# A change to a kernel

A Trainium2 kernel in raw Bass. Each change is traced through the code before it is run; then its result is given, and at the end why.

## The inputs

The reference program's inputs, by name, type and shape:

~~~text
x: float32 [12500, 256]
src: int32 [200000]
dst: int32 [200000]
L0_gnn_W: float32 [256, 256]
L0_gnn_att_src: float32 [4, 64]
L0_gnn_att_dst: float32 [4, 64]
L0_gnn_bias: float32 [256]
L0_gnn_ln_gamma: float32 [256]
L0_gnn_ln_beta: float32 [256]
L0_mix_w_norm1: float32 [256]
L0_mix_w_qkv: float32 [256, 768]
L0_mix_w_out: float32 [256, 256]
L0_mix_b_out: float32 [256]
L0_mix_w_norm2: float32 [256]
L0_ffn_gamma: float32 [256]
L0_ffn_beta: float32 [256]
L0_ffn_Wr: float32 [256, 8]
L0_ffn_br: float32 [8]
L0_ffn_W1: float32 [8, 256, 512]
L0_ffn_b1: float32 [8, 512]
L0_ffn_W2: float32 [8, 512, 256]
L0_ffn_b2: float32 [8, 256]
~~~

## The kernel

This version passes the check below. Parts that the changes do not touch are left out, as marked.

~~~python
from contextlib import ExitStack, contextmanager
import concourse.bass as bass
from concourse import mybir
P = 128
N = 12500
D = 256
E = 200000
TILES = (N + P - 1) // P
TAIL = N - (TILES - 1) * P
NP = TILES * P
GH = 4
GF = D // GH
MH = 8
MF = D // MH
C = D // P
# ... lines 16 to 31 left out
EXPERTS = 8
# ... lines 33 to 49 left out
    def sb(name, shape, dt=F32):
        return ctx.enter_context(nc.sbuf_tensor(name, shape, dt))
# ... lines 52 to 56 left out
    s.mixed = nc.dram_tensor("mixed", [NP, D], F32).ap()
    s.ffn_in = nc.dram_tensor("ffn_in", [NP, D], F32).ap()
# ... lines 59 to 62 left out
    s.sums = s.big[:, :].rearrange("p (t d) -> p t d", d=ROW)
# ... lines 64 to 68 left out
    s.ident = sb("ident", [P, P])
# ... lines 70 to 76 left out
    before = nc.snapshot_sems()
# ... lines 78 to 80 left out
def in_step(eng, steps, lag, count, head, ring):
    assert max(lag) <= head and (count - head) % ring == 0
    for n in range(head):
        for k, step in enumerate(steps):
            if n - lag[k] >= 0:
                step(n - lag[k], (n - lag[k]) % ring, (n - lag[k]) // ring)
    with eng.Fori(0, (count - head) // ring) as i:
        for m in range(ring):
            for k, step in enumerate(steps):
                off = head + m - lag[k]
                step(i * ring + off, off % ring, i + off // ring)
    for n in range(count, count + max(lag)):
        for k, step in enumerate(steps):
            if n - lag[k] < count:
                step(n - lag[k], (n - lag[k]) % ring, (n - lag[k]) // ring)
def from_item(eng, sem, n, first, value):
    if not isinstance(n, int) or n >= first:
        eng.wait_ge(sem, value)
# ... lines 99 to 112 left out
        def sb(name, shape, dt=F32):
            return ctx.enter_context(nc.sbuf_tensor(name, shape, dt))
        def psum(name, shape):
            return ctx.enter_context(nc.psum_tensor(name, shape, F32))
        def sem(name):
            return nc.alloc_semaphore(name=name)
# ... lines 119 to 150 left out
        ps_t = psum("ps_t", [P, 2, 512])
# ... lines 152 to 306 left out
                def normalise(t, u):
                    v.tensor_scalar(r[:, u, :], s.x_tiles[:, bass.ds(t, 1), :].rearrange("p t d -> p (t d)"),
                                    r_scale[:, bass.ds(t, 1)], r_bias[:, bass.ds(t, 1)], ALU.mult, ALU.add).then_inc(r_ready, 1)
# ... lines 310 to 407 left out
def check_inputs(nc, s, dst):
    with ExitStack() as ctx:
        def sb(name, shape, dt=F32):
            return ctx.enter_context(nc.sbuf_tensor(name, shape, dt))
# ... lines 412 to 421 left out
        with nc.Block() as block:
            @block.sync
            def _(sp):
                rows = EPART - 1
# ... lines 426 to 457 left out
        def sb(name, shape, dt=F32):
            return ctx.enter_context(nc.sbuf_tensor(name, shape, dt))
        def sem(name):
            return nc.alloc_semaphore(name=name)
# ... lines 462 to 464 left out
        before = sb("j_before", [P, P])
# ... lines 466 to 571 left out
def shift_by_target(nc, s, plan):
    with ExitStack() as ctx:
        def sb(name, shape, dt=F32):
            return ctx.enter_context(nc.sbuf_tensor(name, shape, dt))
        def sem(name):
            return nc.alloc_semaphore(name=name)
        pairs = sb("l_pairs", [P, G, 2], I32)
        rows = sb("l_rows", [P, G, ROW])
# ... lines 580 to 588 left out
        ps_wide = ctx.enter_context(nc.psum_tensor("l_ps_wide", [P, G, 512], F32))
# ... lines 590 to 596 left out
        with nc.Block() as block:
# ... lines 598 to 615 left out
            def _(pe):
                with pe.If(faulty(pe, s, 1) != 0):
                    with pe.Fori(0, GROUPS) as n:
# ... lines 619 to 621 left out
                        for k in range(G):
                            for h in range(GH):
                                mm = pe.matmul(ps_wide[:, k, h * P:(h + 1) * P], wide[:, k, h, :], s.ident[:, :], start=True, stop=True)
# ... lines 625 to 662 left out
def plan_groups(nc, s, plan):
    with ExitStack() as ctx:
        def sb(name, shape, dt=F32):
            return ctx.enter_context(nc.sbuf_tensor(name, shape, dt))
        def sem(name):
            return nc.alloc_semaphore(name=name)
# ... lines 669 to 676 left out
        after = sb("after", [P, GROUPS])
# ... lines 678 to 683 left out
        ps = [ctx.enter_context(nc.psum_tensor(f"plan_ps{j}", [P, 512], F32)) for j in range(4)]
# ... lines 685 to 697 left out
        with nc.Block() as block:
# ... lines 699 to 705 left out
            def _(pe):
                pe.transpose(ps[0][0:1, 0:P], s.first_edge[:, :], s.ident[:, :]).then_inc(turned, 1)
                pe.wait_ge(step, 8)
                for j, row in enumerate((bounds, ahead, ends)):
                    mm = pe.matmul(ps[1][:, j:j + 1], row[0:1, :], s.ones[0:1, 0:1], start=True, stop=True)
                mm.then_inc(columned, 1)
# ... lines 712 to 776 left out
def attend_edges(nc, s, plan):
    with ExitStack() as ctx:
        def sb(name, shape, dt=F32):
            return ctx.enter_context(nc.sbuf_tensor(name, shape, dt))
        def sem(name):
            return nc.alloc_semaphore(name=name)
        pairs = sb("pairs", [P, RING, G, 2], I32)
        rows = sb("rows", [P, RING, G * ROW])
# ... lines 785 to 792 left out
        ps_hot = ctx.enter_context(nc.psum_tensor("ps_hot", [P, 2, 512], F32))
        ps_tgt = ctx.enter_context(nc.psum_tensor("ps_tgt", [P, 2, 512], F32))
        ps_sum = ctx.enter_context(nc.psum_tensor("ps_sum", [P, 2, 512], F32))
# ... lines 796 to 815 left out
        with nc.Block() as block:
            @block.sync
            def _(sp):
                def load(n, j):
                    first = sp.value_load(plan.edge0[0:1, bass.ds(n, 1)], min_val=0, max_val=E)
                    sp.dma_start(pairs[:, j, :, :], s.edges[bass.ds(first, SPAN), :].rearrange("(p g) k -> p g k", p=P))\
                      .then_inc(pairs_in[j], 16)
# ... lines 823 to 833 left out
            def _(g):
# ... lines 835 to 839 left out
                with g.Fori(0, LOOPS) as i:
                    for j in range(RING):
                        g.wait_ge(pairs_in[j], 16 * i + 16)
                        g.sem_inc(pairs_seen, 1)
# ... lines 844 to 850 left out
            def _(v):
# ... lines 852 to 861 left out
                def score(n, j, turn):
                    v.wait_ge(rows_in[j], turn * (16 * G) + 16 * G)
                    v.wait_ge(tgt_psum, n + 1)
                    v.tensor_tensor(e1[:, j % 2, :, :], rows4[:, j, :, D:ROW], target(j)[:, :, 0:GH], ALU.add).then_inc(scored, 1)
# ... lines 866 to 875 left out
                def weigh(n, j, turn):
                    v.wait_ge(w_ready, n + 1)
                    m = msg[:, j % 4, :, :]
                    for k in range(G):
                        mm = v.tensor_tensor(m[:, k, 0:D].rearrange("p (h f) -> p h f", h=GH),
                                             rows4[:, j, k, 0:D].rearrange("p (h f) -> p h f", h=GH),
                                             m[:, k, D:ROW].unsqueeze(2).to_broadcast([P, GH, GF]), ALU.mult)
                    mm.then_inc(msg_ready, 1)
# ... lines 884 to 891 left out
            def _(act):
                def copy_hotT(n, j, turn):
                    act.wait_ge(hotT_psum, n + 1)
                    act.activation(hotT[:, j % 2, :, :], ps_hot[:, j % 2, 0:G * P].rearrange("p (g n) -> p g n", g=G),
                                   ACT.Copy).then_inc(hotT_ready, 1)
# ... lines 897 to 906 left out
            def _(pe):
                def turn_hot(n, j, turn):
                    pe.wait_ge(hot_ready, n + 1)
                    for k in range(G):
                        mm = pe.transpose(ps_hot[:, j % 2, k * P:(k + 1) * P], hot[:, j, k, :], s.ident[:, :])
                    mm.then_inc(hotT_psum, 1)
                def target_scores(n, j, turn):
# ... lines 914 to 916 left out
                    for k in range(G):
                        mm = pe.matmul(ps_tgt[:, j % 2, k * 2 * GH:(k + 1) * 2 * GH], hotT[:, j % 2, k, :],
                                       s.shift[:, bass.ds(w, 1), :].rearrange("p t k -> p (t k)"), start=True, stop=True)
                    mm.then_inc(tgt_psum, 1)
                def sum_group(n, j, turn):
                    pe.wait_ge(msg_ready, n + 1)
                    for k in range(G):
                        mm = pe.matmul(ps_sum[:, j % 2, 0:ROW], hot[:, j, k, :], msg[:, j % 4, k, :],
                                       start=(k == 0), stop=(k == G - 1))
                    mm.then_inc(sum_psum, 1)
                in_groups(pe, [turn_hot, target_scores, sum_group], [0, 1, 4])
def combine(nc, s, x, gat_bias, w_out, b_out):
    with ExitStack() as ctx:
        def sb(name, shape, dt=F32):
            return ctx.enter_context(nc.sbuf_tensor(name, shape, dt))
        def psum(name):
            return ctx.enter_context(nc.psum_tensor(name, [P, 2, 512], F32))
        def sem(name):
            return nc.alloc_semaphore(name=name)
        h_row = sb("h_row", [P, 4, ROW])
        q_in = sb("q_in", [P, 4, D])
        x_row = sb("x_row", [P, 4, D])
# ... lines 939 to 951 left out
        hh = sb("hh", [P, 4, D])
# ... lines 953 to 956 left out
        loaded = [sem(f"d_loaded{u}") for u in range(4)]
# ... lines 958 to 974 left out
        stored = [sem(f"d_stored{u}") for u in range(4)]
        with nc.Block() as block:
            @block.sync
            def _(sp):
# ... lines 979 to 981 left out
                def load(t, j, turn):
                    count = TAIL if isinstance(t, int) and t == TILES - 1 else P
                    for used in (own_weighed, xn_ready, attended):
                        from_item(sp, used, t, 4, t - 3)
                    sp.dma_start(h_row[:, j, :], s.node_rows[bass.ds(t * P, P), :]).then_inc(loaded[j], 16)
                    sp.dma_start(q_in[:, j, :], s.queries[bass.ds(t * P, P), :]).then_inc(loaded[j], 16)
                    sp.dma_start(x_row[0:count, j, :], x[bass.ds(t * P, count), :]).then_inc(loaded[j], 16)
                in_step(sp, [load], [0], TILES - 1, 5, 4)
                load(TILES - 1, (TILES - 1) % 4, (TILES - 1) // 4)
            def in_tiles(eng, steps, lag):
                in_step(eng, steps, lag, TILES, 6, 4)
            @block.gpsimd
            def _(g):
                g.wait_ge(w_in, 48)
                def add_biases(t, j, turn):
                    g.wait_ge(xn_ready, t + 1)
                    from_item(g, total_ready, t, 4, t - 3)
                    from_item(g, hh_ready, t, 4, t - 3)
                    g.tensor_tensor(xn_bias[:, j, :], xn[:, j, :], bias_b[:, :], ALU.add).then_inc(xn_biased, 1)
                    g.tensor_tensor(xn_bout[:, j, :], xn[:, j, :], bout_b[:, :], ALU.add).then_inc(xn_bouted, 1)
                in_tiles(g, [add_biases], [0])
            @block.scalar
            def _(act):
                act.wait_ge(self_step, 4)
                act.activation(self_w[:, :, :], self_t[:, :, :], ACT.Exp).then_inc(self_exp, 1)
                def normalise(t, j, turn):
                    act.wait_ge(loaded[j], turn * 48 + 48)
                    from_item(act, xn_bouted, t, 4, t - 3)
                    act.activation(xn[:, j, :], x_row[:, j, :], ACT.Identity, bias=s.ln_bias[:, bass.ds(t, 1)],
                                   scale=s.ln_scale[:, bass.ds(t, 1)]).then_inc(xn_ready, 1)
                def copy_headsT(t, j, turn):
                    act.wait_ge(headsT_psum, t + 1)
                    from_item(act, out_psum, t, 2, t - 1)
                    act.activation(headsT[:, j % 2, :, :], ps_at[:, j % 2, 0:D].rearrange("p (c n) -> p c n", c=C),
                                   ACT.Copy).then_inc(headsT_ready, 1)
                def store(t, j, turn):
                    act.wait_ge(hh_ready, t + 1)
                    act.dma_start(s.mixed[bass.ds(t * P, P), :], hh[:, j, :]).then_inc(stored[j], 16)
                in_tiles(act, [normalise, copy_headsT, store], [0, 1, 2])
                for j in range(4):
                    act.wait_ge(stored[j], 16 * len(range(j, TILES, 4)))
            @block.tensor
            def _(pe):
                pe.wait_ge(w_in, 48)
                def attend(t, j, turn):
                    pe.wait_ge(loaded[j], turn * 48 + 48)
                    from_item(pe, heads_ready, t, 2, t - 1)
                    for c in range(C):
                        mm = pe.matmul(ps_a[:, j % 2, c * (P + 4):(c + 1) * (P + 4)], q_in[:, j, c * P:(c + 1) * P], s.kv[:, c, :],
                                       start=True, stop=True)
                    mm.then_inc(attended, 1)
                def turn_heads(t, j, turn):
                    pe.wait_ge(heads_ready, t + 1)
                    from_item(pe, headsT_ready, t, 2, t - 1)
                    for c in range(C):
                        mm = pe.transpose(ps_at[:, j % 2, c * P:(c + 1) * P], heads[:, j % 2, c * P:(c + 1) * P], s.ident[:, :])
                    mm.then_inc(headsT_psum, 1)
                def project_out(t, j, turn):
                    pe.wait_ge(headsT_ready, t + 1)
                    from_item(pe, hh_ready, t, 2, t - 1)
                    for c in range(C):
                        mm = pe.matmul(ps_o[:, j % 2, 0:D], headsT[:, j % 2, c, :], wo[:, c, :], start=(c == 0), stop=(c == C - 1))
                    mm.then_inc(out_psum, 1)
                in_tiles(pe, [attend, turn_heads, project_out], [0, 1, 2])
            @block.vector
            def _(v):
# ... lines 1048 to 1055 left out
                v.tensor_tensor(self_t[:, :, :], self_w[:, :, :], s.sums[:, :, D:ROW], ALU.add).then_inc(self_step, 1)
# ... lines 1057 to 1059 left out
                def total(t):
                    return flat(s.sums, t, slice(0, D))
# ... lines 1062 to 1074 left out
                def divide(t, j, turn):
                    v.wait_ge(z_inverted, t + 1)
                    from_item(v, headsT_psum, t, 2, t - 1)
                    for c in range(C):
                        mm = v.tensor_tensor(heads[:, j % 2, c * P:(c + 1) * P].rearrange("p (j m) -> p j m", j=4),
                                             att(j)[:, c, 0:P].rearrange("p (j m) -> p j m", j=4),
                                             z[:, 1, j % 2, 4 * c:4 * c + 4].unsqueeze(2).to_broadcast([P, 4, MF]), ALU.mult)
                    mm.then_inc(heads_ready, 1)
                def weigh_own(t, j, turn):
                    v.wait_ge(loaded[j], turn * 48 + 48)
# ... lines 1085 to 1095 left out
                def gat_stats(t, j, turn):
                    v.wait_ge(total_ready, t + 1)
                    v.bn_stats(flat(s.gat_stats, t, slice(0, 6)), total(t)).then_inc(s.gat_stat, 1)
                def add_xn(t, j, turn):
                    v.wait_ge(out_psum, t + 1)
                    v.wait_ge(xn_bouted, t + 1)
                    from_item(v, stored[j], t, 4, turn * 16)
                    from_item(v, s.mix_stat, t, 4, t - 3)
                    v.tensor_tensor(hh[:, j, :], ps_o[:, j % 2, 0:D], xn_bout[:, j, :], ALU.add).then_inc(hh_ready, 1)
                def mix_stats(t, j, turn):
                    v.wait_ge(hh_ready, t + 1)
                    v.bn_stats(flat(s.mix_stats, t, slice(0, 6)), hh[:, j, :]).then_inc(s.mix_stat, 1)
                in_tiles(v, [divisor, weigh_own, inverse, add_own, divide, divide_own, add_xn, add_bias, mix_stats, gat_stats],
                         [0, 0, 0, 1, 0, 1, 2, 1, 2, 1])
def join(nc, s, x, gamma, beta, w_norm2):
    with ExitStack() as ctx:
        def sb(name, shape, dt=F32):
# ... lines 1113 to 1120 stand in the diff
        a_gat = sb("a_gat", [P, TILES])
        b_gat = sb("b_gat", [P, TILES])
        a_mix = sb("a_mix", [P, TILES])
        root = sb("e_root", [P, 2, TILES])
# ... lines 1125 to 1137 stand in the diff
        root_in = sem("e_root_in")
        rooted = sem("e_rooted")
        scales_ready = sem("e_scales_ready")
        yl_ready = sem("e_yl_ready")
# ... lines 1142 to 1149 stand in the diff
            @block.sync
            def _(sp):
# ... lines 1152 to 1191 stand in the diff
                v.tensor_tensor(tmp[:, :], mean[:, :], mean[:, :], ALU.mult).then_inc(chain, 1)
                v.wait_ge(chain, 1)
                v.scalar_tensor_tensor(root[:, 1, :], var[:, :], 1e-6, tmp[:, :], ALU.add, ALU.add).then_inc(root_in, 1)
                v.wait_ge(root_in, 1)
                mean_and_variance(v, s.gat_stats, mean[:, :], var[:, :], tmp[:, :], gat_agg)
                v.tensor_scalar(root[:, 0, :], var[:, :], 1e-5, None, ALU.add).then_inc(root_in, 1)
                v.wait_ge(rooted, 2)
                v.reciprocal(a_mix[:, :], root[:, 1, :]).then_inc(scales_ready, 1)
                v.reciprocal(a_gat[:, :], root[:, 0, :]).then_inc(scales_ready, 1)
# ... lines 1201 to 1223 stand in the diff
    part = table[(slice(None), bass.ds(t, 1)) + cols]
    return part.rearrange("p t d -> p (t d)") if len(part.shape) == 3 else part
def route(nc, s, gamma, beta, Wr, br):
    with ExitStack() as ctx:
        def sb(name, shape, dt=F32):
            return ctx.enter_context(nc.sbuf_tensor(name, shape, dt))
        def psum(name):
            return ctx.enter_context(nc.psum_tensor(name, [P, 2, 512], F32))
        def sem(name):
            return nc.alloc_semaphore(name=name)
        TE = [P, TILES, EXPERTS]
        a_in = sb("a_in", [P, TILES])
        b_in = sb("b_in", [P, TILES])
        root = sb("f_root", [P, TILES])
        tmp = sb("f_tmp", [P, TILES])
        gamma_b = sb("f_gamma_b", [P, D])
# ... lines 1240 to 1248 stand in the diff
        picked = [sb("picked0", TE), sb("picked1", TE)]
        work = sb("f_work", TE)
        work2 = sb("f_work2", TE)
        taken = sb("taken", TE)
        totals = sb("totals", TE)
# ... lines 1254 to 1261 left out
        tiles_i = sb("tiles_i", [P, EXPERTS], I32)
        tiles_f = sb("tiles_f", [P, EXPERTS])
        tile_end = sb("tile_end", [P, EXPERTS])
        tile_start = sb("tile_start", [P, EXPERTS])
# ... lines 1266 to 1268 left out
        ps_t = psum("f_ps_t")
        ps_l = psum("f_ps_l")
# ... lines 1271 to 1277 left out
        scales = sem("f_scales")
        centred_ready = sem("f_centred_ready")
        scaled_ready = sem("f_scaled_ready")
        rows_ready = sem("f_rows_ready")
        rowsT_psum = sem("f_rowsT_psum")
# ... lines 1283 to 1296 stand in the diff
                sp.dma_start(gamma_b[:, :], gamma.partition_broadcast(P)).then_inc(w_in, 16)
# ... lines 1298 to 1311 stand in the diff
                       allow_small_or_imprecise_dtypes=True).then_inc(consts, 1)
                g.iota(tile_id[:, :], [[1, EX_TILES]], base=0, channel_multiplier=0,
                       allow_small_or_imprecise_dtypes=True).then_inc(consts, 1)
                g.memset(zeros[:, :], 0.0).then_inc(consts, 1)
                g.memset(owner[:, 0, :], 0.0).then_inc(consts, 1)
# ... lines 1317 to 1319 left out
                                base=0, pattern=[[1, P]], channel_multiplier=-1).then_inc(consts, 1)
            @block.scalar
            def _(act):
                act.wait_ge(root_in, 1)
                act.activation(root[:, :], tmp[:, :], ACT.Sqrt).then_inc(rooted, 1)
# ... lines 1325 to 1360 stand in the diff
                    part = taken[:, k * HALF:(k + 1) * HALF, :].rearrange("p t e -> p (t e)")
                    pe.matmul(ps_rank[:, k, 0:HALF * EXPERTS], earlier[:, :], part, start=True, stop=True)
                    mm = pe.matmul(ps_tot[:, k, 0:HALF * EXPERTS], s.ones[:, :], part, start=True, stop=True)
                mm.then_inc(ranked, 1)
            @block.vector
            def _(v):
# ... lines 1367 to 1374 left out
                v.tensor_scalar(tmp[:, :], b_in[:, :], 1e-5, None, ALU.add).then_inc(root_in, 1)
                v.wait_ge(rooted, 2)
                v.reciprocal(b_in[:, :], root[:, :]).then_inc(chain, 1)
                v.wait_ge(chain, 4)
                v.tensor_tensor(a_in[:, :], a_in[:, :], b_in[:, :], ALU.mult).then_inc(scales, 1)
# ... lines 1380 to 1395 stand in the diff
                def done(ins):
                    n[0] += 1
                    ins.then_inc(step, 1)
                    v.wait_ge(step, n[0])
                def over_experts(a):
                    return a.unsqueeze(2).to_broadcast(TE)
                for k, table in enumerate((logits, work)):
                    done(v.tensor_reduce(best[:, k, :], table[:, :, :], AX.X, ALU.max))
                    done(v.tensor_tensor(work2[:, :, :], table[:, :, :], over_experts(best[:, k, :]), ALU.is_ge))
                    done(v.scalar_tensor_tensor(place[:, :, :], work2[:, :, :], -float(EXPERTS), lane[:, :, :], ALU.mult, ALU.add))
                    done(v.tensor_reduce(lowest[:, k, :], place[:, :, :], AX.X, ALU.min))
                    done(v.tensor_tensor(picked[k][:, :, :], place[:, :, :], over_experts(lowest[:, k, :]), ALU.is_equal))
                    if k == 0:
                        done(v.tensor_scalar(work2[:, :, :], picked[0][:, :, :], -1.0, 1.0, ALU.mult, ALU.add))
                        done(v.tensor_tensor(place[:, :, :], logits[:, :, :], work2[:, :, :], ALU.mult))
# ... lines 1411 to 1420 left out
                for k in range(2):
                    done(v.tensor_copy(totals[:, k * HALF:(k + 1) * HALF, :], ps_tot[:, k, 0:HALF * EXPERTS].rearrange(halves, e=EXPERTS)))
                for e in range(EXPERTS):
# ... lines 1424 to 1427 left out
                done(v.tensor_tensor_scan(tile_end[:, :], tiles_f[:, :], zeros[:, 0:EXPERTS], 0.0, ALU.add, ALU.add))
                done(v.tensor_tensor(tile_start[:, :], tile_end[:, :], tiles_f[:, :], ALU.subtract))
                done(v.tensor_tensor(place[:, :, :], running[:, :, :], totals[:, :, :], ALU.subtract))
                for k in range(2):
                    part = slice(k * HALF, (k + 1) * HALF)
                    done(v.tensor_tensor(work[:, part, :], place[:, part, :], ps_rank[:, k, 0:HALF * EXPERTS].rearrange(halves, e=EXPERTS), ALU.add))
# ... lines 1434 to 1438 left out
                for e in range(EXPERTS):
                    done(v.scalar_tensor_tensor(owner[:, 1 - e % 2, :], tile_id[:, :], tile_end[0:1, e:e + 1], owner[:, e % 2, :], ALU.is_ge, ALU.add))
                done(v.tensor_scalar(s.expert_of[:, :], owner[:, EXPERTS % 2, :], float(EXPERTS - 1), None, ALU.min))
def scatter_rows(nc, s):
    with ExitStack() as ctx:
        rows = ctx.enter_context(nc.sbuf_tensor("g_rows", [P, 4, D], F32))
        index = ctx.enter_context(nc.sbuf_tensor("g_index", [P, 4, 2], I32))
        loaded = [nc.alloc_semaphore(name=f"g_loaded{j}") for j in range(4)]
        scattered = [[nc.alloc_semaphore(name=f"g_scattered{j}_{k}") for k in range(2)] for j in range(4)]
        indexed = nc.alloc_semaphore(name="g_indexed")
        with nc.Block() as block:
            @block.sync
            def _(sp):
                def load(t, j, turn):
                    row = fixed(sp, t * P)
                    times = fixed(sp, turn * 16)
                    for k in range(2):
                        from_item(sp, scattered[j][k], t, 4, times)
                    sp.dma_start(rows[:, j, :], s.ffn_in[bass.ds(row, P), :]).then_inc(loaded[j], 16)
                in_step(sp, [load], [0], TILES, 6, 4)
            @block.gpsimd
            def _(g):
                def scatter(t, j, turn, count=P):
                    g.wait_ge(loaded[j], turn * 16 + 16)
                    g.sem_inc(s.wait_seen, 1)
                    g.tensor_copy(index[:, j, :], s.slot[:, :, bass.ds(t, 1)].rearrange("p k t -> p (k t)")).then_inc(indexed, 1)
                    g.wait_ge(indexed, t + 1)
                    g.sem_inc(s.wait_seen, 1)
                    for k in range(2):
                        g.indirect_dma_start(s.expert_in, bass.IndirectOffsetOnAxis(ap=index[0:count, j, k:k + 1], axis=0),
                                             rows[0:count, j, :], None).then_inc(scattered[j][k], 16)
                def scatter_or_tail(t, j, turn):
                    scatter(t, j, turn, TAIL if isinstance(t, int) and t == TILES - 1 else P)
                in_step(g, [scatter_or_tail], [0], TILES - 1, 5, 4)
# ... lines 1473 to 1476 left out
def run_experts(nc, s, W1, b1, W2, b2):
    with ExitStack() as ctx:
        def sb(name, shape, dt=F32):
            return ctx.enter_context(nc.sbuf_tensor(name, shape, dt))
        def psum(name):
            return ctx.enter_context(nc.psum_tensor(name, [P, 2, 512], F32))
        def sem(name):
            return nc.alloc_semaphore(name=name)
        w1 = sb("w1", [P, EXPERTS, C * HID])
        w2 = sb("w2", [P, EXPERTS, HC * D])
        b1T = sb("b1T", [P, EXPERTS * HC])
        b2_b = sb("b2_b", [P, EXPERTS, D])
        rows = sb("x_rows", [P, EX_RING, D])
        rowsT = sb("x_rowsT", [P, 2, C, P])
# ... lines 1491 to 1493 left out
        ps_t = psum("x_ps_t")
# ... lines 1495 to 1497 left out
        loaded = [sem(f"x_loaded{j}") for j in range(EX_RING)]
        stored = [sem(f"x_stored{j}") for j in range(EX_RING)]
        rowsT_psum = sem("x_rowsT_psum")
        rowsT_ready = sem("x_rowsT_ready")
# ... lines 1502 to 1506 left out
        def in_tiles(eng, steps, lag):
            in_step(eng, steps, lag, EX_TILES, EX_HEAD, EX_RING)
        def expert(eng, n):
            return eng.value_load(s.expert_of[0:1, bass.ds(n, 1)], min_val=0, max_val=EXPERTS - 1)
        with nc.Block() as block:
            @block.sync
            def _(sp):
                for e in range(EXPERTS):
# ... lines 1515 to 1519 left out
                def load(n, j, turn):
                    row = fixed(sp, n * P)
                    from_item(sp, rowsT_psum, n, EX_RING, n - EX_RING + 1)
                    sp.dma_start(rows[:, j, :], s.expert_in[bass.ds(row, P), :]).then_inc(loaded[j], 16)
                def store(n, j, turn):
                    row = fixed(sp, n * P)
                    sp.wait_ge(out_ready, n + 1)
                    sp.dma_start(s.expert_out[bass.ds(row, P), :], outs[:, j, :]).then_inc(stored[j], 16)
                in_tiles(sp, [load, store], [0, EX_HEAD])
                for j in range(EX_RING):
                    sp.wait_ge(stored[j], 16 * (EX_TILES // EX_RING))
            WEIGHTS = 16 * (EXPERTS * (2 + HC) + 1)
            @block.tensor
            def _(pe):
                pe.wait_ge(w_in, WEIGHTS)
                def turn_rows(n, j, turn):
                    pe.wait_ge(loaded[j], turn * 16 + 16)
                    from_item(pe, rowsT_ready, n, 2, n - 1)
                    for c in range(C):
                        mm = pe.transpose(ps_t[:, j % 2, c * P:(c + 1) * P], rows[:, j, c * P:(c + 1) * P], s.ident[:, :])
                    mm.then_inc(rowsT_psum, 1)
                def up(n, j, turn):
                    pe.wait_ge(w1_ready, n + 1)
                    pe.wait_ge(rowsT_ready, n + 1)
                    from_item(pe, act_ready, n, 2, n - 1)
                    for k in range(HC):
                        for c in range(C):
                            a = c * HID + k * P
                            mm = pe.matmul(ps_hT[:, j % 2, k * P:(k + 1) * P], w1_now[:, j % 2, a:a + P], rowsT[:, j % 2, c, :],
                                           start=(c == 0), stop=(c == C - 1))
                    mm.then_inc(hT_psum, 1)
                def down(n, j, turn):
# ... lines 1552 to 1554 left out
                    for c in range(HC):
                        mm = pe.matmul(ps_out[:, j % 2, 0:D], actT[:, j % 2, c, :],
                                       w2[:, bass.ds(e, 1), c * D:(c + 1) * D].rearrange("p e n -> p (e n)"),
                                       start=(c == 0), stop=(c == HC - 1))
                    mm.then_inc(out_psum, 1)
                in_tiles(pe, [turn_rows, down, up], [0, 3, 1])
            @block.scalar
            def _(act):
                act.wait_ge(w_in, WEIGHTS)
                def gelu(n, j, turn):
                    e = expert(act, n)
                    act.wait_ge(hT_psum, n + 1)
                    for c in range(HC):
                        ins = act.activation(actT[:, j % 2, c, :], ps_hT[:, j % 2, c * P:(c + 1) * P], ACT.Gelu,
                                             bias=b1T[:, bass.ds(e * HC + c, 1)])
# ... lines 1570 to 1572 left out
            def _(v):
                v.wait_ge(w_in, WEIGHTS)
                def copy_rowsT(n, j, turn):
                    v.wait_ge(rowsT_psum, n + 1)
                    v.tensor_copy(rowsT[:, j % 2, :, :], ps_t[:, j % 2, 0:D].rearrange("p (c n) -> p c n", c=C)).then_inc(rowsT_ready, 1)
                def add_bias(n, j, turn):
# ... lines 1579 to 1581 left out
                    v.tensor_tensor(outs[:, j, :], ps_out[:, j % 2, 0:D], flat(b2_b, e, slice(0, D)), ALU.add).then_inc(out_ready, 1)
# ... lines 1583 to 1587 left out
def finish(nc, s, out):
    with ExitStack() as ctx:
        def sb(name, shape, dt=F32):
            return ctx.enter_context(nc.sbuf_tensor(name, shape, dt))
        def sem(name):
            return nc.alloc_semaphore(name=name)
        rows = sb("k_rows", [P, 4, 2 * D])
# ... lines 1595 to 1601 left out
        stored = [sem(f"k_stored{j}") for j in range(4)]
        with nc.Block() as block:
            @block.gpsimd
            def _(g):
                def gather(t, j, turn):
                    count = TAIL if isinstance(t, int) and t == TILES - 1 else P
# ... lines 1608 to 1610 left out
                    g.sem_inc(s.wait_seen, 1)
                    for k in range(2):
                        g.indirect_dma_start(rows[0:count, j, k * D:(k + 1) * D], None, s.expert_out,
                                             bass.IndirectOffsetOnAxis(ap=index[0:count, j, k:k + 1], axis=0)).then_inc(gathered[j], 16)
# ... lines 1615 to 1617 left out
            def _(v):
                def first(t, j, turn):
                    from_item(v, summed, t, 2, t - 1)
                    v.wait_ge(gathered[j], turn * 32 + 32)
                    v.scalar_tensor_tensor(part[:, j % 2, :], rows[:, j, 0:D], s.weight[:, 0, bass.ds(t, 1)],
                                           flat(s.sums, t, slice(0, D)), ALU.mult, ALU.add).then_inc(halfway, 1)
# ... lines 1624 to 1630 left out
            def _(sp):
                def store(t, j, turn):
                    count = TAIL if isinstance(t, int) and t == TILES - 1 else P
                    row = fixed(sp, t * P)
                    sp.wait_ge(summed, t + 1)
                    sp.dma_start(out[bass.ds(row, count), :], result[0:count, j, :]).then_inc(stored[j], 16)
                in_step(sp, [store], [0], TILES - 1, 5, 4)
                store(TILES - 1, (TILES - 1) % 4, (TILES - 1) // 4)
                for j in range(4):
                    sp.wait_ge(stored[j], 16 * len(range(j, TILES, 4)))
class Plan:
    pass
def program(nc, x, src, dst, W, att_src, att_dst, gat_bias, ln_gamma, ln_beta, w_norm1, w_qkv, w_out, b_out, w_norm2,
            gamma, beta, Wr, br, W1, b1, W2, b2, out):
    with ExitStack() as ctx:
        def sb(name, shape, dt=F32):
            return ctx.enter_context(nc.sbuf_tensor(name, shape, dt))
# ... lines 1648 to 1669 left out
        with stage(nc), ExitStack() as stats_ctx:
            s.gat_stats = stats_ctx.enter_context(nc.sbuf_tensor("gat_stats", [P, TILES, 6], F32))
# ... lines 1672 to 1699 left out
~~~

## The check

Each version is built for the chip and then run in the instruction-level simulator with its race detector on. The run must end, and the outputs must be finite and agree with the reference within bounds. A version can fail by a data race, a semaphore race, a deadlock, NaN or inf, wrong values, a read of memory that it has not written, or a refusal by the build. The simulator fills memory that was never written with NaN and refuses most reads of bytes that still belong to an earlier tile. The race detector takes semaphore waits and drains, with what follows from them, as order. Queue order serves between TensorE's matmuls and transposes, except in the row-tile case below; on another engine it does not order a compute instruction's write after an earlier compute instruction's read, whatever the distance. It also counts as data races, when nothing orders them, two engines on one PSUM bank and 32-partition quadrant, reads included; two matmuls from different row tiles of one tiling mode into one bank and quadrant; and two Pool instructions in which different Q7 cores both read or both write the same 16 partitions, the cores being counted from each operand's start partition. A wait on an engine's compute instruction covers its earlier compute instructions. Most reads of SBUF or PSUM bytes last written under another tensor's name are refused, padding included.

## Change 1, to the kernel above

~~~diff
--- before.py
+++ after.py
@@ -1113,8 +1113,8 @@
             return ctx.enter_context(nc.sbuf_tensor(name, shape, dt))
         def sem(name):
             return nc.alloc_semaphore(name=name)
-        x_row = sb("e_x_row", [P, 2, D])
-        hh = sb("e_hh", [P, 2, D])
+        x_row = sb("e_x_row", [P, 4, D])
+        hh = sb("e_hh", [P, 4, D])
         mean = sb("e_mean", [P, TILES])
         var = sb("e_var", [P, TILES])
         tmp = sb("e_tmp", [P, TILES])
@@ -1125,13 +1125,13 @@
         gamma_b = sb("gamma_b", [P, D])
         beta_b = sb("beta_b", [P, D])
         w2_b = sb("w2_b", [P, D])
-        yl = sb("yl", [P, 2, D])
-        hr = sb("hr", [P, 2, D])
-        hw = sb("hw", [P, 2, D])
-        both = sb("both", [P, 2, D])
-        g1 = sb("g1", [P, 3, D])
+        yl = sb("yl", [P, 4, D])
+        hr = sb("hr", [P, 4, D])
+        hw = sb("hw", [P, 4, D])
+        both = sb("both", [P, 4, D])
+        g = sb("e_g", [P, 3, 4, D])
         w_in = sem("e_w_in")
-        loaded = [sem(f"e_loaded{u}") for u in range(2)]
+        loaded = [sem(f"e_loaded{u}") for u in range(4)]
         gat_agg = sem("e_gat_agg")
         mix_agg = sem("e_mix_agg")
         chain = sem("e_chain")
@@ -1142,8 +1142,10 @@
         hr_ready = sem("e_hr_ready")
         hw_ready = sem("e_hw_ready")
         both_ready = sem("e_both_ready")
-        g_step = sem("e_g_step")
-        tile_done = sem("e_tile_done")
+        scaled = sem("e_scaled")
+        biased = sem("e_biased")
+        relu_added = sem("e_relu_added")
+        state_ready = sem("e_state_ready")
         stat = sem("e_stat")
         stat_agg = sem("e_stat_agg")
         with nc.Block() as block:
@@ -1152,40 +1154,43 @@
                 sp.dma_start(gamma_b[:, :], gamma.partition_broadcast(P)).then_inc(w_in, 16)
                 sp.dma_start(beta_b[:, :], beta.partition_broadcast(P)).then_inc(w_in, 16)
                 sp.dma_start(w2_b[:, :], w_norm2.partition_broadcast(P)).then_inc(w_in, 16)
-                sp.sem_inc(tile_done, 2)
-                def load(t, u, rows):
-                    sp.wait_ge(tile_done, t + 1)
-                    sp.dma_start(hh[:, u, :], s.mixed[bass.ds(t * P, P), :]).then_inc(loaded[u], 16)
-                    sp.dma_start(x_row[0:rows, u, :], x[bass.ds(t * P, rows), :]).then_inc(loaded[u], 16)
-                with sp.Fori(0, TILES - 3, 2) as t0:
-                    load(t0, 0, P)
-                    load(t0 + 1, 1, P)
-                load(TILES - 2, 0, P)
-                load(TILES - 1, 1, TAIL)
+                def load(t, j, turn):
+                    count = TAIL if isinstance(t, int) and t == TILES - 1 else P
+                    for used in (both_ready, relu_added):
+                        from_item(sp, used, t, 4, t - 3)
+                    sp.dma_start(hh[:, j, :], s.mixed[bass.ds(t * P, P), :]).then_inc(loaded[j], 16)
+                    sp.dma_start(x_row[0:count, j, :], x[bass.ds(t * P, count), :]).then_inc(loaded[j], 16)
+                in_step(sp, [load], [0], TILES - 1, 5, 4)
+                load(TILES - 1, (TILES - 1) % 4, (TILES - 1) // 4)
+            def in_tiles(eng, steps, lag):
+                in_step(eng, steps, lag, TILES, 6, 4)
             @block.gpsimd
             def _(g):
                 g.wait_ge(w_in, 48)
-                with g.Fori(0, TILES - 1, 2) as t0:
-                    for u in range(2):
-                        t = t0 + u
-                        g.wait_ge(hr_ready, t + 1)
-                        g.tensor_tensor(hw[:, u, :], hr[:, u, :], w2_b[:, :], ALU.mult).then_inc(hw_ready, 1)
-                        g.wait_ge(hw_ready, t + 1)
-                        g.tensor_tensor(both[:, u, :], hw[:, u, :], hh[:, u, :], ALU.add).then_inc(both_ready, 1)
+                def weigh(t, j, turn):
+                    g.wait_ge(hr_ready, t + 1)
+                    from_item(g, both_ready, t, 4, t - 3)
+                    g.tensor_tensor(hw[:, j, :], hr[:, j, :], w2_b[:, :], ALU.mult).then_inc(hw_ready, 1)
+                def add_hh(t, j, turn):
+                    g.wait_ge(hw_ready, t + 1)
+                    from_item(g, state_ready, t, 4, t - 3)
+                    g.tensor_tensor(both[:, j, :], hw[:, j, :], hh[:, j, :], ALU.add).then_inc(both_ready, 1)
+                in_tiles(g, [weigh, add_hh], [0, 1])
             @block.scalar
             def _(act):
                 act.wait_ge(root_in, 2)
                 act.activation(root[:, 0, :], root[:, 0, :], ACT.Sqrt).then_inc(rooted, 1)
                 act.activation(root[:, 1, :], root[:, 1, :], ACT.Sqrt).then_inc(rooted, 1)
                 act.wait_ge(scales_ready, 3)
-                with act.Fori(0, TILES - 1, 2) as t0:
-                    for u in range(2):
-                        t = t0 + u
-                        act.wait_ge(tile_done, t + 1)
-                        act.activation(yl[:, u, :], s.sums[:, bass.ds(t, 1), 0:D].rearrange("p t d -> p (t d)"), ACT.Identity,
-                                       bias=b_gat[:, bass.ds(t, 1)], scale=a_gat[:, bass.ds(t, 1)]).then_inc(yl_ready, 1)
-                        act.wait_ge(loaded[u], 16 * t0 + 32)
-                        act.activation(hr[:, u, :], hh[:, u, :], ACT.Copy, scale=a_mix[:, bass.ds(t, 1)]).then_inc(hr_ready, 1)
+                def normalise(t, j, turn):
+                    from_item(act, scaled, t, 4, t - 3)
+                    act.activation(yl[:, j, :], flat(s.sums, t, slice(0, D)), ACT.Identity,
+                                   bias=b_gat[:, bass.ds(t, 1)], scale=a_gat[:, bass.ds(t, 1)]).then_inc(yl_ready, 1)
+                def divide(t, j, turn):
+                    act.wait_ge(loaded[j], turn * 32 + 32)
+                    from_item(act, hw_ready, t, 4, t - 3)
+                    act.activation(hr[:, j, :], hh[:, j, :], ACT.Copy, scale=a_mix[:, bass.ds(t, 1)]).then_inc(hr_ready, 1)
+                in_tiles(act, [normalise, divide], [0, 0])
             @block.vector
             def _(v):
                 mean_and_variance(v, s.mix_stats, mean[:, :], var[:, :], tmp[:, :], mix_agg)
@@ -1201,23 +1206,27 @@
                 v.wait_ge(scales_ready, 2)
                 v.scalar_tensor_tensor(b_gat[:, :], mean[:, :], -1.0, a_gat[:, :], ALU.mult, ALU.mult).then_inc(scales_ready, 1)
                 v.wait_ge(w_in, 48)
-                with v.Fori(0, TILES - 1, 2) as t0:
-                    for u in range(2):
-                        t = t0 + u
-                        state = s.sums[:, bass.ds(t, 1), 0:D].rearrange("p t d -> p (t d)")
-                        v.wait_ge(yl_ready, t + 1)
-                        v.tensor_tensor(g1[:, 0, :], yl[:, u, :], gamma_b[:, :], ALU.mult).then_inc(g_step, 1)
-                        v.wait_ge(g_step, 4 * t + 1)
-                        v.tensor_tensor(g1[:, 1, :], g1[:, 0, :], beta_b[:, :], ALU.add).then_inc(g_step, 1)
-                        v.wait_ge(g_step, 4 * t + 2)
-                        v.wait_ge(loaded[u], 16 * t0 + 32)
-                        v.scalar_tensor_tensor(g1[:, 2, :], g1[:, 1, :], 0.0, x_row[:, u, :], ALU.max, ALU.add).then_inc(g_step, 1)
-                        v.wait_ge(g_step, 4 * t + 3)
-                        v.wait_ge(both_ready, t + 1)
-                        v.tensor_tensor(state, g1[:, 2, :], both[:, u, :], ALU.add).then_inc(g_step, 1)
-                        v.wait_ge(g_step, 4 * t + 4)
-                        v.sem_inc(tile_done, 1)
-                        v.bn_stats(s.gat_stats[:, bass.ds(t, 1), :].rearrange("p t k -> p (t k)"), state).then_inc(stat, 1)
+                def scale(t, j, turn):
+                    v.wait_ge(yl_ready, t + 1)
+                    from_item(v, biased, t, 4, t - 3)
+                    v.tensor_tensor(g[:, 0, j, :], yl[:, j, :], gamma_b[:, :], ALU.mult).then_inc(scaled, 1)
+                def bias(t, j, turn):
+                    v.wait_ge(scaled, t + 1)
+                    from_item(v, relu_added, t, 4, t - 3)
+                    v.tensor_tensor(g[:, 1, j, :], g[:, 0, j, :], beta_b[:, :], ALU.add).then_inc(biased, 1)
+                def relu_add(t, j, turn):
+                    v.wait_ge(biased, t + 1)
+                    v.wait_ge(loaded[j], turn * 32 + 32)
+                    from_item(v, state_ready, t, 4, t - 3)
+                    v.scalar_tensor_tensor(g[:, 2, j, :], g[:, 1, j, :], 0.0, x_row[:, j, :], ALU.max, ALU.add).then_inc(relu_added, 1)
+                def add_both(t, j, turn):
+                    v.wait_ge(relu_added, t + 1)
+                    v.wait_ge(both_ready, t + 1)
+                    v.tensor_tensor(flat(s.sums, t, slice(0, D)), g[:, 2, j, :], both[:, j, :], ALU.add).then_inc(state_ready, 1)
+                def statistics(t, j, turn):
+                    v.wait_ge(state_ready, t + 1)
+                    v.bn_stats(flat(s.gat_stats, t, slice(0, 6)), flat(s.sums, t, slice(0, D))).then_inc(stat, 1)
+                in_tiles(v, [scale, add_both, bias, statistics, relu_add], [0, 2, 0, 2, 1])
                 v.wait_ge(stat, TILES)
                 mean_and_variance(v, s.gat_stats, s.state_mean[:, :], s.state_var[:, :], tmp[:, :], stat_agg)
 def flat(table, t, *cols):
@@ -1240,9 +1249,9 @@
         beta_b = sb("f_beta_b", [P, D])
         wr = sb("wr", [P, C, EXPERTS])
         br_b = sb("br_b", [P, EXPERTS])
-        centred = sb("centred", [P, 2, D])
-        scaled = sb("scaled", [P, 2, D])
-        rows = sb("f_rows", [P, 2, D])
+        centred = sb("centred", [P, 4, D])
+        scaled = sb("scaled", [P, 4, D])
+        rows = sb("f_rows", [P, 4, D])
         rowsT = sb("f_rowsT", [P, 2, C, P])
         logits = sb("logits", TE)
         lane = sb("lane", TE)
@@ -1283,14 +1292,15 @@
         rowsT_ready = sem("f_rowsT_ready")
         logit_psum = sem("f_logit_psum")
         logit_ready = sem("f_logit_ready")
-        row_free = sem("f_row_free")
-        stored = [sem(f"f_stored{u}") for u in range(2)]
+        stored = [sem(f"f_stored{u}") for u in range(4)]
         gap_ready = sem("f_gap_ready")
         odds_ready = sem("f_odds_ready")
         taken_ready = sem("f_taken_ready")
         ranked = sem("f_ranked")
         step = sem("f_step")
         HALF = TILES // 2
+        def in_tiles(eng, steps, lag):
+            in_step(eng, steps, lag, TILES, 6, 4)
         with nc.Block() as block:
             @block.sync
             def _(sp):
@@ -1298,14 +1308,12 @@
                 sp.dma_start(beta_b[:, :], beta.partition_broadcast(P)).then_inc(w_in, 16)
                 sp.dma_start(br_b[:, :], br.partition_broadcast(P)).then_inc(w_in, 16)
                 sp.dma_start(wr[:, :, :], Wr.rearrange("(c p) e -> p c e", p=P)).then_inc(w_in, 16)
-                sp.sem_inc(row_free, 2)
-                with sp.Fori(0, TILES - 1, 2) as t0:
-                    for u in range(2):
-                        t = t0 + u
-                        sp.wait_ge(rows_ready, t + 1)
-                        sp.dma_start(s.ffn_in[bass.ds(t * P, P), :], rows[:, u, :]).then_inc(stored[u], 16)
-                        sp.wait_ge(stored[u], 8 * t0 + 16)
-                        sp.sem_inc(row_free, 1)
+                def store(t, j, turn):
+                    sp.wait_ge(rows_ready, t + 1)
+                    sp.dma_start(s.ffn_in[bass.ds(t * P, P), :], rows[:, j, :]).then_inc(stored[j], 16)
+                in_tiles(sp, [store], [1])
+                for j in range(4):
+                    sp.wait_ge(stored[j], 16 * len(range(j, TILES, 4)))
             @block.gpsimd
             def _(g):
                 g.iota(lane[:, :, :], [[0, TILES], [1, EXPERTS]], base=0, channel_multiplier=0,
@@ -1325,36 +1333,33 @@
                 act.wait_ge(root_in, 2)
                 act.activation(root[:, :], tmp[:, :], ACT.Sqrt).then_inc(rooted, 1)
                 act.wait_ge(scales, 2)
-                def centre(t, u):
-                    act.activation(centred[:, u, :], flat(s.sums, t, slice(0, D)), ACT.Identity,
+                def centre(t, j, turn):
+                    from_item(act, scaled_ready, t, 4, t - 3)
+                    act.activation(centred[:, j, :], flat(s.sums, t, slice(0, D)), ACT.Identity,
                                    bias=b_in[:, bass.ds(t, 1)], scale=a_in[:, bass.ds(t, 1)]).then_inc(centred_ready, 1)
-                def copy_rowsT(t, u):
+                def copy_rowsT(t, j, turn):
                     act.wait_ge(rowsT_psum, t + 1)
-                    act.activation(rowsT[:, u, :, :], ps_t[:, u, 0:D].rearrange("p (c n) -> p c n", c=C), ACT.Copy).then_inc(rowsT_ready, 1)
-                centre(0, 0)
-                centre(1, 1)
-                with act.Fori(0, TILES - 3, 2) as t0:
-                    for u in range(2):
-                        copy_rowsT(t0 + u, u)
-                        centre(t0 + u + 2, u)
-                for u in range(2):
-                    copy_rowsT(TILES - 2 + u, u)
+                    from_item(act, logit_psum, t, 2, t - 1)
+                    act.activation(rowsT[:, j % 2, :, :], ps_t[:, j % 2, 0:D].rearrange("p (c n) -> p c n", c=C), ACT.Copy).then_inc(rowsT_ready, 1)
+                in_tiles(act, [centre, copy_rowsT], [0, 1])
                 act.wait_ge(gap_ready, 1)
                 act.activation(odds[:, :], gap[:, :], ACT.Exp).then_inc(odds_ready, 1)
             @block.tensor
             def _(pe):
                 pe.wait_ge(w_in, 64)
-                with pe.Fori(0, TILES - 1, 2) as t0:
-                    for u in range(2):
-                        t = t0 + u
-                        pe.wait_ge(rows_ready, t + 1)
-                        for c in range(C):
-                            mm = pe.transpose(ps_t[:, u, c * P:(c + 1) * P], rows[:, u, c * P:(c + 1) * P], s.ident[:, :])
-                        mm.then_inc(rowsT_psum, 1)
-                        pe.wait_ge(rowsT_ready, t + 1)
-                        for c in range(C):
-                            mm = pe.matmul(ps_l[:, u, 0:EXPERTS], rowsT[:, u, c, :], wr[:, c, :], start=(c == 0), stop=(c == C - 1))
-                        mm.then_inc(logit_psum, 1)
+                def turn_rows(t, j, turn):
+                    pe.wait_ge(rows_ready, t + 1)
+                    from_item(pe, rowsT_ready, t, 2, t - 1)
+                    for c in range(C):
+                        mm = pe.transpose(ps_t[:, j % 2, c * P:(c + 1) * P], rows[:, j, c * P:(c + 1) * P], s.ident[:, :])
+                    mm.then_inc(rowsT_psum, 1)
+                def score(t, j, turn):
+                    pe.wait_ge(rowsT_ready, t + 1)
+                    from_item(pe, logit_ready, t, 2, t - 1)
+                    for c in range(C):
+                        mm = pe.matmul(ps_l[:, j % 2, 0:EXPERTS], rowsT[:, j % 2, c, :], wr[:, c, :], start=(c == 0), stop=(c == C - 1))
+                    mm.then_inc(logit_psum, 1)
+                in_tiles(pe, [turn_rows, score], [1, 2])
                 pe.wait_ge(consts, 6)
                 pe.wait_ge(taken_ready, 1)
                 for k in range(2):
@@ -1380,16 +1385,19 @@
                 v.wait_ge(scales, 1)
                 v.scalar_tensor_tensor(b_in[:, :], s.state_mean[:, :], -1.0, a_in[:, :], ALU.mult, ALU.mult).then_inc(scales, 1)
                 v.wait_ge(w_in, 64)
-                with v.Fori(0, TILES - 1, 2) as t0:
-                    for u in range(2):
-                        t = t0 + u
-                        v.wait_ge(centred_ready, t + 1)
-                        v.tensor_tensor(scaled[:, u, :], centred[:, u, :], gamma_b[:, :], ALU.mult).then_inc(scaled_ready, 1)
-                        v.wait_ge(scaled_ready, t + 1)
-                        v.wait_ge(row_free, t + 1)
-                        v.tensor_tensor(rows[:, u, :], scaled[:, u, :], beta_b[:, :], ALU.add).then_inc(rows_ready, 1)
-                        v.wait_ge(logit_psum, t + 1)
-                        v.tensor_tensor(flat(logits, t, slice(0, EXPERTS)), ps_l[:, u, 0:EXPERTS], br_b[:, :], ALU.add).then_inc(logit_ready, 1)
+                def scale(t, j, turn):
+                    v.wait_ge(centred_ready, t + 1)
+                    from_item(v, rows_ready, t, 4, t - 3)
+                    v.tensor_tensor(scaled[:, j, :], centred[:, j, :], gamma_b[:, :], ALU.mult).then_inc(scaled_ready, 1)
+                def bias(t, j, turn):
+                    v.wait_ge(scaled_ready, t + 1)
+                    from_item(v, stored[j], t, 4, turn * 16)
+                    from_item(v, rowsT_psum, t, 4, t - 3)
+                    v.tensor_tensor(rows[:, j, :], scaled[:, j, :], beta_b[:, :], ALU.add).then_inc(rows_ready, 1)
+                def add_br(t, j, turn):
+                    v.wait_ge(logit_psum, t + 1)
+                    v.tensor_tensor(flat(logits, t, slice(0, EXPERTS)), ps_l[:, j % 2, 0:EXPERTS], br_b[:, :], ALU.add).then_inc(logit_ready, 1)
+                in_tiles(v, [scale, add_br, bias], [0, 2, 1])
                 v.wait_ge(consts, 6)
                 v.wait_ge(logit_ready, TILES)
                 n = [0]
~~~

### Trace

1. The hunks in order.
 - join buffers: `x_row`, `hh`, `yl`, `hr`, `hw`, `both` go from 2 to 4 slots. `g1` [P,3,D] becomes `g` [P,3,4,D]. `loaded` has four semaphores.
 - join semaphores: `g_step` and `tile_done` go. `scaled`, `biased`, `relu_added` and `state_ready` come.
 - join sync, gpsimd, scalar and vector: the loops by two become `in_step` schedules over 98 tiles.
 - route buffers: `centred`, `scaled`, `rows` go to 4 slots; `rowsT`, `ps_t`, `ps_l` stay at 2, indexed `j % 2`.
 - route semaphores: `row_free` goes and `stored` has four.
 - route sync: `store` with lag 1. Scalar: `centre`, `copy_rowsT` with lags 0, 1. Tensor: `turn_rows`, `score` with lags 1, 2. Vector: `scale`, `add_br`, `bias` with lags 0, 2, 1.

2. Schedule arithmetic. TILES = 98 and TAIL = 84. For 98 items with head 6 and ring 4, (98 - 6) % 4 = 0, giving 23 loop trips. For join's load, 97 items with head 5 give 92 / 4 = 23 trips, and the last tile uses slot 97 % 4 = 1, turn 24. In the loop with lag 2, `off` starts at 4, so every looped item is at least 4 and the unconditional waits for non-integer items suit it. The assertion holds.

3. join load. Does anything still read a slot when it is refilled? Load 4 waits `both_ready` and `relu_added` at 1. `add_hh(0)` waits `hw_ready`, behind `weigh(0)`, behind `hr_ready` of `divide(0)`, so both readers of `hh` slot 0 are finished, and `relu_add(0)` is the reader of `x_row`. Each turn adds 32, and the wait is `turn * 32 + 32`. The next increments come only after both consumers waited. Tile 97 fills 84 partitions of `x_row` slot 1. The other 44 hold tile 93 under the same name, so they are written.

4. join's work slots. Tile 4 rewrites slot 0 in each case.
 - `yl` waits `scaled` 1, `hr` waits `hw_ready` 1 and `hw` waits `both_ready` 1.
 - `both` waits `state_ready` 1.
 - `g[:, 0]` waits `biased` 1, `g[:, 1]` waits `relu_added` 1 and `g[:, 2]` waits `state_ready` 1.
 Each is the increment of the slot's reader. Even on one Vector queue the write after the read is therefore ordered by a semaphore. `add_both` overwrites tile t of `s.sums` after `normalise(t)` read it, through `yl_ready`, `scaled`, `biased` and `relu_added`. `statistics` waits `state_ready`.

5. Name clash: does `g` the tensor meet `g` the engine? The gpsimd function has its own parameter `g`; the vector function takes `v`, so its `g[:, 0, j, :]` is the tensor. No clash. All Pool operands are SBUF and start at partition 0.

6. Can join deadlock? Vector trip n is scale(n), add_both(n-2), bias(n), statistics(n-2), relu_add(n-1). At n = 2, `add_both(0)` needs `relu_add(0)`, issued on trip 1, and `add_hh(0)`. Pool trip 1 is weigh(1), add_hh(0). `weigh(1)` needs `divide(1)`, which needs load 1 and no earlier consumer. In a middle trip n = 50, `add_both(48)` sits behind `weigh(49)`, which needs load 49, hence `relu_add(45)` from trip 46. Every dependency goes to an earlier trip, so join moves.

7. Space. join gains 12 KiB for six buffers and 9 KiB for `g`; route gains 6 KiB. The total cannot be formed with `s.big` and other allocations left out; no refusal shows in the printed lines.

8. route slots. `centred` waits `scaled_ready`, `scaled` waits `rows_ready`, and `rows` waits both its store (`turn * 16`) and `rowsT_psum`. For t = 4, turn = 1: store 0 gives 16 and the transposes of tile 0 give 1. `ps_t` slot 0 at t = 2 waits `rowsT_ready` 1; `rowsT` waits `logit_psum` 1; `ps_l` waits `logit_ready` 1. The two halves of `ps_t` and of `ps_l` are [P,2,512] F32, one 2 KiB bank each, so Scalar or Vector reads one bank while TensorE fills the other. The buffer guards close.

9. Does the route schedule progress? `in_step` issues steps in list order for each n. Vector has `[scale, add_br, bias], [0, 2, 1]`:
 - n = 0: scale(0).
 - n = 1: scale(1), bias(0).
 - n = 2: scale(2), add_br(0), bias(1).
 TensorE has `[turn_rows, score], [1, 2]`:
 - n = 1: turn_rows(0).
 - n = 2: turn_rows(1), score(0).
 Scalar has centre(0); centre(1), copy_rowsT(0); centre(2), copy_rowsT(1).

10. Running it. Vector finishes scale(0), scale(1) and bias(0), so `rows_ready` = 1. TensorE does `turn_rows(0)`, `rowsT_psum` = 1, and Scalar does `copy_rowsT(0)`, `rowsT_ready` = 1, then centre(2). Vector does scale(2) and reaches `add_br(0)`: `v.wait_ge(logit_psum, t + 1)`, with `logit_psum` = 0 and 1 needed. The only producer is `score(0)`, which stands on TensorE after `turn_rows(1)`.

11. Can `turn_rows(1)` pass? It begins `pe.wait_ge(rows_ready, t + 1)`, here 2. The second increment comes from `bias(1)`, which stands on Vector after `add_br(0)`. So Vector waits at `add_br(0)` for `score(0)`, TensorE waits at `turn_rows(1)` for `bias(1)`, and each producer is behind the other's wait. Could queue reordering free it? The Trainium skill says that only LDWEIGHTS is pulled ahead on TensorE while matmuls keep program order, and that Vector's queue is strict FIFO. Neither the transpose nor the bias can pass a wait that stands before it. The cycle is closed.

12. The remaining engines. Scalar stops at `copy_rowsT(1)`, which wants `rowsT_psum` 2. Sync finishes `store(0)` and stops at `store(1)`, which wants `rows_ready` 2. Neither increments `logit_psum` or `rows_ready`, so nothing outside the pair can break the cycle. It depends on no timing.

13. Weighing. The new join rings close on their reader's semaphores, and route's slot guards are also right. The fault is the order of Vector's steps against TensorE's: `add_br` of item n-2 precedes `bias` of item n-1, while `turn_rows` of n-1 precedes `score` of n-2. It strikes at n = 2 on every schedule, and no race precedes it in the printed lines. The forecast is a deadlock in `route`, with Vector at `logit_psum` ≥ 1 and TensorE at `rows_ready` ≥ 2.

Verdict before the run: it deadlocks (chance of passing: 3 in 100).

### Result

The version deadlocked.

~~~text
DeadlockException: Deadlock detected!
simulate(): machine quiescent with 24 timeline(s) still parked — deadlock:
  core 0 I-4656: parked on SemWait { wait: SyncWait { sync_type: semaphore, id: 158, ant_name: Some("f_rows_ready"), wait_mode: sem_ge_imm, wait_value: Some(2), wait_reg: None }, receive_overhead_ns: 0 }
  core 0 I-4742: parked on SemWait { wait: SyncWait { sync_type: semaphore, id: 159, ant_name: Some("f_rowsT_psum"), wait_mode: sem_ge_imm, wait_value: Some(2), wait_reg: None }, receive_overhead_ns: 8 }
  core 0 I-4860: parked on SemWait { wait: SyncWait { sync_type: semaphore, id: 158, ant_name: Some("f_rows_ready"), wait_mode: sem_ge_imm, wait_value: Some(2), wait_reg: None }, receive_overhead_ns: 29 }
  core 0 I-4988: parked on SemWait { wait: SyncWait { sync_type: semaphore, id: 161, ant_name: Some("f_logit_psum"), wait_mode: sem_ge_imm, wait_value: Some(1), wait_reg: None }, receive_overhead_ns: 7 }
[cut]
~~~

## Trying a fix

Steps 9 to 11 found it. I-4988, `f_logit_psum` 1, is Vector's `add_br(0)`; the two `f_rows_ready` 2 lines are `turn_rows(1)` and `store(1)`; `f_rowsT_psum` 2 is `copy_rowsT(1)`. The rest is cut. `bias` must precede `add_br`, matching TensorE's order.

~~~diff
--- before.py
+++ after.py
@@ -1398,5 +1398,5 @@
                     v.wait_ge(logit_psum, t + 1)
                     v.tensor_tensor(flat(logits, t, slice(0, EXPERTS)), ps_l[:, j % 2, 0:EXPERTS], br_b[:, :], ALU.add).then_inc(logit_ready, 1)
-                in_tiles(v, [scale, add_br, bias], [0, 2, 1])
+                in_tiles(v, [scale, bias, add_br], [0, 1, 2])
                 v.wait_ge(consts, 6)
                 v.wait_ge(logit_ready, TILES)
~~~

At n = 2, `bias(1)` now raises `rows_ready` to 2 before Vector waits in `add_br(0)`, so `turn_rows(1)` and then `score(0)` run. In later trips `bias(n-1)` needs only `stored` and `rowsT_psum` of item n-5. Every guard, lag and slot stays, and no space is added. In `join`, `add_both(n-2)` needs `relu_add(n-5)` at the latest through load n-1, so no like cycle shows. The remaining risk is a hidden race after the former stop. Chance of passing: 91 in 100.

The patched version passed the check.

The patched version passed, though it was not run on a chip. The run confirms that the cycle is gone and no second fault shows. Vector's order of issue really changes, so the patch cures the fault and gives up no part of the change.

Not "`bias` must precede `add_br`": by count, `score` before `turn_rows` on TensorE would also do (not run). `bias(n-1)` does not need "only" those two: it also waits `scaled_ready`.

## Why change 1 failed

The rule comes from the code: `in_step` issues steps in list order for each n, and a queue stops at an unmet wait. Before the change, Vector ran `bias` then `add_br` tile by tile, and TensorE transposed then scored, so the orders agreed.

A chip would hang too: the Trainium skill's page on debugging hangs lists unsatisfiable semaphore waits as a cause.

The trace in hindsight. Steps 9 to 11 decided it: the trip listing at n = 2 and the two waits that stand before each other's producer.

Step 6 is false in "Every dependency goes to an earlier trip": `bias(n)` needs `scale(n)`, and `statistics(n-2)` needs `add_both(n-2)`, both on the same trip but earlier in Vector's list. Its conclusion that `join` moves still holds, and the patched version ran through.

Step 7 rested on left-out allocations; the run shows that the build accepted the space.

To carry over. When loops on two or more engines become staggered steps with lags, write out one trip of each queue in list order. For every wait, check that its producer does not stand behind a wait that needs, directly or through other queues, something issued later on the waiting queue.
